# A change to a kernel

A Trainium2 kernel in Tile for eight cores. Each change is traced through the code before it is run; then its result is given, and at the end why.

## The inputs

From the reference program:

~~~python
kernel_name = 'mk_recurrent_d1_jaxref_r8_bebc3c'
~~~

The reference program's inputs, by name, type and shape, before any split over the cores:

~~~text
L0_attn_x: bfloat16 [16, 512, 128]
L0_attn_norm_gamma: bfloat16 [128]
L0_attn_norm_beta: bfloat16 [128]
L0_attn_in_w: bfloat16 [128, 512]
L0_attn_in_b: bfloat16 [512]
L0_attn_dw_w: bfloat16 [256, 7]
L0_attn_dw_b: bfloat16 [256]
L0_attn_log_decay: bfloat16 [256]
L0_attn_mix_w: bfloat16 [256, 256]
L0_attn_mix_b: bfloat16 [256]
L0_attn_out_w: bfloat16 [256, 128]
L0_attn_out_b: bfloat16 [128]
L0_ffn_Wr: bfloat16 [128, 8]
L0_ffn_Wg: bfloat16 [8, 128, 512]
L0_ffn_Wu: bfloat16 [8, 128, 512]
L0_ffn_Wd: bfloat16 [8, 512, 128]
~~~

## The kernel

This version passes the check below.

~~~python
import concourse.bass as bass
import concourse.tile as tile
from concourse import mybir
from concourse.libnrt import get_dma_mask_from_physical, logical_to_physical_core_id, PhysicalAddress
from concourse.masks import make_identity, make_upper_triangular
F32 = mybir.dt.float32
BF = mybir.dt.bfloat16
I32 = mybir.dt.int32
ACT = mybir.ActivationFunctionType
OP = mybir.AluOpType
AX = mybir.AxisListType
ET = mybir.EngineType
NE, HID, T, KC = 8, 512, 512, 7
CAP = 104
EPS = 1e-5
DSCALE = float(1.0 / (12.0 ** 0.5))
LAT = {"PE": 197, "ACT": 170, "DVE": 180, "POOL": 170}
SELF = {"PE": 0, "ACT": 120, "DVE": 127, "POOL": 105}
AHEAD = 120
LAG0 = 6
OVD = 5
class Task:
    def __init__(self, name, eng, dur, deps, fn, due, acq, rel):
        self.name, self.eng, self.dur, self.deps, self.fn = name, eng, dur, deps, fn
        self.due, self.acq, self.rel = due, acq, rel
        self.start = self.end = None
class Plan:
    def __init__(self, clocks, banks):
        self.clk, self.tasks, self.B = dict(clocks), {}, {}
        self.free = {b: 0 for b in banks}
        self.own, self.held = {}, {}
    def add(self, name, eng, dur, deps, fn, due, acq=None, rel=()):
        self.tasks[name] = Task(name, eng, dur, [d for d in deps if d], fn, due, acq, rel)
    def ready(self, x):
        r = 0
        for d in x.deps:
            y = self.tasks[d]
            if y.end is None:
                return None
            r = max(r, y.end + (SELF[y.eng] if y.eng == x.eng else LAT.get(y.eng, 0)))
        if x.acq:
            key, n, cls, cap = x.acq
            if self.held.get(cls, 0) + n > cap or len(self.free) < n:
                return None
            r = max(r, sorted(self.free.values())[n - 1])
        return r
    def solve(self):
        left = list(self.tasks.values())
        order = []
        while left:
            best = None
            cand = {}
            for x in left:
                r = self.ready(x)
                if r is None:
                    continue
                e = max(self.clk.values()) if x.eng == "ALL" else self.clk[x.eng]
                cand.setdefault(x.eng, []).append((max(r, e), x))
            for eng, c in cand.items():
                s0 = min(s for s, _ in c)
                s, x = min(((s, x) for s, x in c if s <= s0 + AHEAD), key=lambda v: (v[1].due, v[0]))
                if best is None or s < best[0]:
                    best = (s, x)
            s, x = best
            x.start, x.end = s, s + x.dur
            if x.eng == "ALL":
                for k in self.clk:
                    self.clk[k] = x.end
            else:
                self.clk[x.eng] = x.end
            if x.acq:
                key, n, cls, _ = x.acq
                bs = sorted(self.free, key=lambda b: (self.free[b], b))[:n]
                for b in bs:
                    del self.free[b]
                self.own[key] = (bs, cls)
                self.B[key] = bs
                self.held[cls] = self.held.get(cls, 0) + n
            for key in x.rel:
                bs, cls = self.own.pop(key)
                self.held[cls] -= len(bs)
                for b in bs:
                    self.free[b] = x.end + LAT.get(x.eng, 0)
            left.remove(x)
            order.append(x)
        order.sort(key=lambda x: x.start)
        return order
def input_shard_spec():
    return {"L0_attn_x": (("core_a", "core_b", "hbm"), None, None)}
def kernel(tc, ins, outs):
    groups = [list(range(8))]
    with (
        tc.sbuf_pool(name="const", bufs=1) as cp,
        tc.sbuf_pool(name="work", bufs=3) as kp,
        tc.psum_pool(name="ps", bufs=1) as pp,
    ):
        recv = cp.tile([128, 16, 512], BF, name="recv")
        with tc.collective(replica_groups=groups, sems=4, shared_outs=[recv[:]]) as cc:
            Kern(tc, ins, outs[0], cc, recv, cp, kp, pp).run()
class Kern:
    def __init__(self, tc, ins, out, cc, recv, cp, kp, pp):
        self.tc, self.nc, self.ins, self.out = tc, tc.nc, ins, out
        self.cc, self.recv, self.cp, self.kp, self.pp = cc, recv, cp, kp, pp
    def t(self, shape, dt, name):
        return self.cp.tile(shape, dt, name=name)
    def bank(self, i):
        return self.PS[:, i, :]
    def bankb(self, i):
        return self.PS[:, i, :].bitcast(BF)[:, 0:512].rearrange("p (n c) -> p n c", n=4)
    def load(self):
        nc, ins, t = self.nc, self.ins, self.t
        S, D = nc.scalar, nc.sync
        self.X = t([128, 8, 128], BF, "X")
        for s in range(2):
            (D if s == 0 else S).dma_start(out=self.X[:, 4 * s : 4 * s + 4, :], in_=ins["L0_attn_x"][s].rearrange("(p n) c -> p n c", n=4))
        def vec(nm, k, eng):
            v = t([128, k], BF, "v_" + nm)
            eng.dma_start(out=v[:], in_=ins["L0_attn_" + nm][:].rearrange("(k p) -> p k", p=128))
            return v
        self.inw = t([128, 512], BF, "inw")
        D.dma_start(out=self.inw[:], in_=ins["L0_attn_in_w"][:, :])
        self.dww = t([128, 2, KC], BF, "dww")
        S.dma_start(out=self.dww[:], in_=ins["L0_attn_dw_w"][:, :].rearrange("(m p) k -> p m k", p=128))
        self.wr = t([128, NE], BF, "wr")
        S.dma_start(out=self.wr[:], in_=ins["L0_ffn_Wr"][:, :])
        self.gam = vec("norm_gamma", 1, D)
        self.bet = vec("norm_beta", 1, D)
        self.inb = vec("in_b", 4, D)
        self.ldc = vec("log_decay", 2, D)
        self.mxw = t([128, 2, 256], BF, "mxw")
        D.dma_start(out=self.mxw[:], in_=ins["L0_attn_mix_w"][:, :].rearrange("(m p) k -> p m k", p=128))
        self.dwb = vec("dw_b", 2, D)
        self.mxb = vec("mix_b", 2, D)
        self.ouw = t([128, 2, 128], BF, "ouw")
        D.dma_start(out=self.ouw[:], in_=ins["L0_attn_out_w"][:, :].rearrange("(m p) k -> p m k", p=128))
        self.oub = t([128, 128], BF, "oub")
        D.dma_start(out=self.oub[:], in_=ins["L0_attn_out_b"][:].partition_broadcast(128))
        self.wg, self.wu, self.wd = [], [], []
        for e in range(NE):
            a, b, d = t([128, HID], BF, f"wg{e}"), t([128, HID], BF, f"wu{e}"), t([128, 4, 128], BF, f"wd{e}")
            D.dma_start(out=a[:], in_=ins["L0_ffn_Wg"][e])
            D.dma_start(out=b[:], in_=ins["L0_ffn_Wu"][e])
            D.dma_start(out=d[:], in_=ins["L0_ffn_Wd"][e].rearrange("(p k) c -> p k c", k=4))
            self.wg.append(a)
            self.wu.append(b)
            self.wd.append(d)
    def consts(self):
        nc, t = self.nc, self.t
        G, V, S = nc.gpsimd, nc.vector, nc.scalar
        self.PS = self.pp.tile([128, 8, 512], F32, name="PS")
        self.zer = t([128, 512], BF, "zer")
        V.memset(self.zer[:], 0.0)
        wm = t([128, 1], F32, "wm")
        V.memset(wm[:], 0.0)
        S.activation(wm[:], wm[:], ACT.Silu)
        self.ones = t([128, 128], BF, "ones")
        V.memset(self.ones[:], 1.0)
        self.ident = t([128, 128], BF, "ident")
        make_identity(nc, self.ident[:])
        self.tie = t([128, NE], F32, "tie")
        G.iota(self.tie[:], [[-1, NE]], base=NE, channel_multiplier=0, allow_small_or_imprecise_dtypes=True)
        self.ltri = t([128, 128], BF, "ltri")
        make_upper_triangular(nc, self.ltri[:], 1.0, diag=False)
        self.iota = t([128, CAP, NE], BF, "iota")
        G.iota(self.iota[:], [[1, CAP], [0, NE]], base=1, channel_multiplier=0, allow_small_or_imprecise_dtypes=True)
        self.accD = t([128, 8, 128], BF, "accD")
        self.st = t([128, 8, 6], F32, "st")
        self.mv = t([128, 8, 2], F32, "mv")
        self.rr = t([128, 2, 8], F32, "rr")
        self.nmr = t([128, 8], F32, "nmr")
        self.xn1 = t([128, 8, 128], BF, "xn1")
        self.xn2 = t([128, 8, 128], BF, "xn2")
        self.xT = t([128, 8, 128], BF, "xT")
        self.sr = t([128, 8, 128], BF, "sr")
        self.xo = t([128, 8, 128], BF, "xo")
        self.G = t([128, 8, CAP, NE], BF, "G")
        self.Gw = t([128, 8, NE, CAP], BF, "Gw")
        self.GT = t([CAP, NE, 8, 128], BF, "GT")
        self.vb = [t([128, 2, T + 8], BF, f"vb{s}") for s in range(2)]
        for s in range(2):
            V.memset(self.vb[s][:, :, 0:8], 0.0)
        self.diag = t([128, 2, KC, 128], BF, "diag")
        self.dwf = t([128, 2, KC], F32, "dwf")
        self.dec = t([128, 2], F32, "dec")
        self.thd = t([128, 2], F32, "thd")
        self.cbias = t([128, 2], F32, "cbias")
        self.inws = t([128, 512], BF, "inws")
        self.ub = t([128, 4], F32, "ub")
        self.ubh = t([128, 2], F32, "ubh")
        self.cs = t([128, NE], F32, "cs")
        self.ouwh = t([128, 2, 128], BF, "ouwh")
    def stats(self, s):
        V = self.nc.vector
        r = range(4 * s, 4 * s + 4)
        return [lambda n=n: V.bn_stats(self.st[:, n, :], self.X[:, n, :]) for n in r] + [
            lambda n=n: V.bn_aggr(self.mv[:, n, :], self.st[:, n, :]) for n in r]
    def rstd(self, s):
        V, t = self.nc.vector, self.t
        a = slice(4 * s, 4 * s + 4)
        var = self.mv[:, a, 1]
        ve, y, w = (t([128, 2, 4], F32, f"{k}{s}") for k in ("ve", "ynr", "wnr"))
        L = [
            lambda: V.tensor_scalar(ve[:, 0, :], var, EPS, None, OP.add),
            lambda: V.tensor_scalar(ve[:, 1, :], var, 1.0 + EPS, EPS * EPS, OP.mult, OP.add),
            lambda: V.tensor_scalar(y[:].bitcast(I32), ve[:].bitcast(I32), -0.5, 1596981241.0, OP.mult, OP.add),
        ]
        for it, (ca, cb) in enumerate(((-0.703952253, 1.681914091), (-0.5, 1.5))):
            o = self.rr[:, :, a] if it == 1 else y[:]
            L += [
                lambda ca=ca: V.scalar_tensor_tensor(w[:], y[:], ca, y[:], OP.mult, OP.mult),
                lambda: V.tensor_tensor(w[:], w[:], ve[:], OP.mult),
                lambda cb=cb, o=o: V.scalar_tensor_tensor(o, w[:], cb, y[:], OP.add, OP.mult),
            ]
        return L
    def norm2(self, s):
        V = self.nc.vector
        return [lambda n=n: V.tensor_scalar(self.xn2[:, n, :], self.X[:, n, :], self.mv[:, n, 0:1], self.rr[:, 1, n : n + 1], OP.subtract, OP.mult)
                for n in range(4 * s, 4 * s + 4)]
    def nmr_(self, s):
        a = slice(4 * s, 4 * s + 4)
        self.nc.vector.scalar_tensor_tensor(self.nmr[:, a], self.mv[:, a, 0], -1.0, self.rr[:, 0, a], OP.mult, OP.mult)
    def norm1(self, n):
        self.nc.scalar.activation(self.xn1[:, n, :], self.X[:, n, :], ACT.Identity, bias=self.nmr[:, n : n + 1], scale=self.rr[:, 0, n : n + 1])
    def resid(self, s):
        a = slice(4 * s, 4 * s + 4)
        self.nc.gpsimd.tensor_tensor(self.xo[:, a, :], self.xn1[:, a, :], self.oub[:].unsqueeze(1).to_broadcast([128, 4, 128]), OP.add)
    def raw_t(self, s):
        S, P = self.nc.scalar, self.nc.tensor
        px = self.bankb(s)
        for n in range(4):
            P.transpose(px[:, n, :], self.X[:, 4 * s + n, :], self.ident[:])
        S.copy(self.xT[:, 4 * s : 4 * s + 4, :], px)
    def prep(self):
        V, S, P = self.nc.vector, self.nc.scalar, self.nc.tensor
        ps = self.bank(7)
        for j in range(4):
            P.matmul(ps[:, j : j + 1], self.inw[:, j * 128 : (j + 1) * 128], self.bet[:, 0:1], start=True, stop=True)
        P.matmul(ps[:, 8 : 8 + NE], self.ones[:], self.wr[:], start=True, stop=True)
        S.activation(self.thd[:], self.ldc[:], ACT.Tanh, scale=0.5)
        L = [
            lambda: V.tensor_tensor(self.ub[:], ps[:, 0:4], self.inb[:], OP.add),
            lambda: V.tensor_copy(self.cs[:], ps[:, 8 : 8 + NE]),
            lambda: V.tensor_scalar(self.ubh[:], self.ub[:, 0:2], 0.5, None, OP.mult),
            lambda: V.tensor_scalar(self.dec[:], self.thd[:], 0.5, 0.5, OP.mult, OP.add),
        ]
        return L
    def diags(self, m, eng):
        if eng is self.nc.scalar:
            return [lambda k=k: eng.activation(self.diag[:, m, k, :], self.ident[:], ACT.Identity, scale=self.dwf[:, m, k : k + 1]) for k in range(KC)]
        return [lambda k=k: eng.tensor_scalar(self.diag[:, m, k, :], self.ident[:], self.dwf[:, m, k : k + 1], None, OP.mult) for k in range(KC)]
    def logits(self, s):
        P = self.nc.tensor
        self.plg = self.bank(7)[:, 64:128]
        for n in range(4 * s, 4 * s + 4):
            P.matmul(self.plg[:, n * NE : n * NE + NE], self.xT[:, n, :], self.wr[:], start=True, stop=True)
    def route_tiles(self):
        t = self.t
        sh = self.sh = [128, 8, NE]
        for k in ("lg", "lg2", "eq", "o1", "o2"):
            setattr(self, k, t(sh, F32, k))
        self.A = t(sh, BF, "A")
        self.m1, self.m2, self.q = t([128, 8], F32, "m1"), t([128, 8], F32, "m2"), t([128, 8], F32, "q")
    def route(self, s):
        V = self.nc.vector
        a = slice(4 * s, 4 * s + 4)
        sh = [128, 4, NE]
        tb = self.tie[:].unsqueeze(1).to_broadcast(sh)
        lg, lg2, eq, q = self.lg[:, a, :], self.lg2[:, a, :], self.eq[:, a, :], self.q[:, a]
        def first_max(src, m, oh):
            return [
                lambda: V.tensor_reduce(m, src, AX.X, OP.max),
                lambda: V.tensor_tensor(eq, src, m.unsqueeze(2).to_broadcast(sh), OP.is_equal),
                lambda: V.tensor_tensor(eq, eq, tb, OP.mult),
                lambda: V.tensor_reduce(q, eq, AX.X, OP.max),
                lambda: V.tensor_tensor(oh, tb, q.unsqueeze(2).to_broadcast(sh), OP.is_equal),
            ]
        o1, o2 = self.o1[:, a, :], self.o2[:, a, :]
        return ([
            lambda: V.tensor_tensor(lg, self.mv[:, a, 0].unsqueeze(2).to_broadcast(sh), self.cs[:].unsqueeze(1).to_broadcast(sh), OP.mult),
            lambda: V.tensor_tensor(lg, self.b(f"lg{s}")[:, 0:32].rearrange("p (n e) -> p n e", e=NE), lg, OP.subtract),
        ] + first_max(lg, self.m1[:, a], o1)
            + [lambda: V.scalar_tensor_tensor(lg2, o1, -3.0e38, lg, OP.mult, OP.add)]
            + first_max(lg2, self.m2[:, a], o2)
            + [lambda: V.tensor_tensor(self.A[:, a, :], o1, o2, OP.add)])
    def place_tiles(self):
        self.pm = self.t(self.sh, BF, "pm")
        self.cw = self.t(self.sh, BF, "cw")
        self.cmx = self.t([128, 2], F32, "cmx")
        self.flag = self.t([1, 1], I32, "flag")
    def onehot(self, n):
        V = self.nc.vector
        V.tensor_tensor(self.G[:, n], self.iota[:], self.pm[:, n, :].unsqueeze(1).to_broadcast([128, CAP, NE]), OP.is_equal)
    def wonehot(self, n):
        self.nc.gpsimd.tensor_tensor(self.Gw[:, n], self.G[:, n].rearrange("p j e -> p e j"), self.cw[:, n, :].unsqueeze(2).to_broadcast([128, NE, CAP]), OP.mult)
    def overflow(self, bk):
        tc, nc, t, ins = self.tc, self.nc, self.t, self.ins
        V, S, P, D, G = nc.vector, nc.scalar, nc.tensor, nc.sync, nc.gpsimd
        fv = nc.values_load(self.flag[0:1, 0:1], min_val=0, max_val=1,
                            skip_runtime_bounds_check_because="a comparison writes 0 or 1")
        cwo = t([128, 8, NE], F32, "cwo")
        cwe = t([128, 8], F32, "cwe")
        x1T = t([128, 2, 4, 128], BF, "x1T")
        acc = t([128, 8, 128], F32, "accf")
        hh = t([128, 4, T], BF, "hh")
        sl = t([128, T], BF, "slo")
        a, b, d = t([128, HID], BF, "wgo"), t([128, HID], BF, "wuo"), t([128, 4, 128], BF, "wdo")
        with tc.If(fv > 0, preferred_fallthrough_block=False):
            V.scalar_tensor_tensor(cwo[:], self.pm[:], float(CAP), self.cw[:], OP.is_gt, OP.mult)
            V.memset(acc[:], 0.0)
            for s in range(2):
                p1 = self.bankb(bk[2])
                for n in range(4):
                    P.transpose(p1[:, n, :], self.xn1[:, 4 * s + n, :], self.ident[:])
                V.tensor_copy(x1T[:, s], p1)
            with tc.For_i(0, NE) as e:
                D.dma_start(out=a[:], in_=ins["L0_ffn_Wg"][bass.ds(e, 1)].rearrange("o c h -> c (o h)"))
                D.dma_start(out=b[:], in_=ins["L0_ffn_Wu"][bass.ds(e, 1)].rearrange("o c h -> c (o h)"))
                D.dma_start(out=d[:], in_=ins["L0_ffn_Wd"][bass.ds(e, 1)].rearrange("o (p k) c -> p (o k) c", k=4))
                V.tensor_copy(cwe[:], cwo[:, :, bass.ds(e, 1)].rearrange("p n o -> p (n o)"))
                for s in range(2):
                    xr = x1T[:, s].rearrange("c n p -> c (n p)")
                    for k in range(4):
                        pg, pu = self.bank(bk[0]), self.bank(bk[1])
                        P.matmul(pg[:], a[:, k:HID:4], xr, start=True, stop=True)
                        P.matmul(pu[:], b[:, k:HID:4], xr, start=True, stop=True)
                        S.activation(sl[:], pg[:], ACT.Silu)
                        V.tensor_tensor(hh[:, k, :], pu[:], sl[:], OP.mult)
                    pe = self.bank(bk[2])
                    for n in range(4):
                        for k in range(4):
                            P.matmul(pe[:, n * 128 : n * 128 + 128], hh[:, k, n * 128 : n * 128 + 128], d[:, k, :], start=(k == 0), stop=(k == 3))
                    for n in range(4):
                        q = 4 * s + n
                        V.scalar_tensor_tensor(acc[:, q, :], pe[:, n * 128 : n * 128 + 128], cwe[:, q : q + 1], acc[:, q, :], OP.mult, OP.add)
            V.tensor_copy(self.accD[:], acc[:])
    def send(self, o, n0, n1, idx, last):
        tc, nc, cc, recv, out = self.tc, self.nc, self.cc, self.recv, self.out
        s, a, b = n0 // 4, n0 % 4, (n1 - 1) % 4 + 1
        eng = [ET.Pool, ET.SP] + ([ET.Activation] if last else [])
        for arm in tc.SwitchCoreId(eng):
            me = arm.logical % 8
            base = arm.logical - me
            phys0 = logical_to_physical_core_id(base, arm.node_id_4)
            if me:
                p0 = PhysicalAddress.from_phys(phys0 % 128, node_id=arm.node_id_4)
                cc.remote_dma(
                    recv[:, 2 * me + s, a * 128 : b * 128],
                    o[:].rearrange("p n c -> p (n c)"),
                    remote_sem=cc.sems[idx],
                    pid=p0.pnc,
                    routing_id=p0.rid,
                    dma_engine_mask=get_dma_mask_from_physical(int(arm) % 128, phys0 % 128),
                )
            else:
                ov = out[:, :, :].rearrange("q (p n) c -> p q n c", n=4)
                nc.sync.dma_start(out=ov[:, s, a:b, :], in_=o[:])
                if idx == 0:
                    cc.wait_entry_barrier(synchronizes=[recv[:]])
                inc = 0
                for r in range(1, 8):
                    pr = logical_to_physical_core_id(base + r, arm.node_id_4) % 128
                    inc += bin(get_dma_mask_from_physical(pr, phys0 % 128)).count("1")
                cc.wait_inc(cc.sems[idx], inc, acquire=[recv[:]])
                for eng, r0, r1 in ((nc.sync, 1, 5), (nc.scalar if last else nc.sync, 5, 8)):
                    eng.dma_start(
                        out=ov[:, 2 * r0 + s : 2 * r1 + s - 1 : 2, a:b, :],
                        in_=recv[:, 2 * r0 + s : 2 * r1 + s - 1 : 2, a * 128 : b * 128].rearrange("p q (n c) -> p q n c", c=128))
    def run(self):
        with self.tc.manual_schedule(engines={ET.PE, ET.Activation, ET.DVE, ET.Pool}):
            self.go()
    def warm(self, n):
        for _ in range(n):
            self.nc.tensor.matmul(self.bank(3), self.zer[:, 0:128], self.zer[:], start=True, stop=True)
    def go(self):
        V, G, S, P = self.nc.vector, self.nc.gpsimd, self.nc.scalar, self.nc.tensor
        def each(L):
            for f in L:
                f()
        self.load()
        self.consts()
        self.route_tiles()
        self.place_tiles()
        self.plg = {}
        self.warm(8)
        G.tensor_copy(self.dwf[:], self.dww[:])
        G.memset(self.accD[:], 0.0)
        gamf = self.t([128, 1], F32, "gamf")
        S.copy(gamf[:], self.gam[:])
        S.activation(self.inws[:], self.inw[:], ACT.Identity, scale=gamf[:, 0:1])
        each(self.stats(0))
        self.raw_t(0)
        self.raw_t(1)
        pre = self.prep()
        each(self.rstd(0))
        each(self.norm2(0))
        each(pre)
        self.nmr_(0)
        self.warm(2)
        self.p = Plan({"PE": 14490, "ACT": 14320, "DVE": 15250, "POOL": 12900},
                      {0: 14400, 1: 14400, 2: 0, 3: 14490, 4: 0, 5: 0, 6: 0, 7: 15250})
        self.front()
        self.experts()
        for x in self.p.solve():
            x.fn()
        self.send(self.o[3], 6, 8, 3, True)
    def b(self, key, i=0):
        return self.bank(self.p.B[key][i])
    def bb(self, key):
        return self.bankb(self.p.B[key][0])
    def front(self):
        V, G, S, P = self.nc.vector, self.nc.gpsimd, self.nc.scalar, self.nc.tensor
        t, add = self.t, self.p.add
        def one(key):
            return (key, 1, "T", 8 if key[:2] in self.early else 2)
        self.early = {"t0", "v0", "g0", "c0", "lg", "po", "t1", "v1", "g1"}
        def chain(pre, eng, durs, fns, deps, due):
            prev = deps
            for k, (d, f) in enumerate(zip(durs, fns)):
                add(f"{pre}.{k}", eng, d, prev, f, due + 0.001 * k)
                prev = [f"{pre}.{k}"]
            return prev[0]
        xnT = [t([128, T], BF, f"xnT{s}") for s in range(2)]
        tg = [t([128, 2, T], BF, f"tg{s}") for s in range(2)]
        gv = [t([128, 2, T], BF, f"gv{s}") for s in range(2)]
        sc = [t([128, 2, T], BF, f"sc{s}") for s in range(2)]
        def tr(s):
            for n in range(4):
                P.transpose(self.bb(f"t{s}")[:, n, :], self.xn2[:, 4 * s + n, :], self.ident[:])
        def trc(s):
            S.copy(xnT[s][:].rearrange("c (p n) -> c p n", n=4), self.bb(f"t{s}").rearrange("c n p -> c p n"))
        def proj(key, col, s):
            P.matmul(self.b(key), self.inws[:, col : col + 128], xnT[s][:], start=True, stop=True)
        def lgt(s):
            self.plg[s] = self.b(f"lg{s}")
            for j in range(4):
                P.matmul(self.plg[s][:, j * NE : j * NE + NE], self.xT[:, 4 * s + j, :], self.wr[:], start=True, stop=True)
        def conv(s, m, k0, k1):
            for k in range(k0, k1):
                P.matmul(self.b(f"c{s}{m}"), self.diag[:, m, k, :], self.vb[s][:, m, 2 + k : 2 + k + T], start=(k == 0), stop=False)
        def mixin(s, m):
            for q in range(2):
                P.matmul(self.b(f"c{s}{m}"), self.mxw[:, q, m * 128 : m * 128 + 128], sc[s][:, q, :], start=False, stop=(q == 1))
        def scan(s, m, h):
            w = T // 2
            c = slice(h * w, h * w + w)
            init = sc[s][:, m, w - 1 : w] if h else 0.0
            V.tensor_tensor_scan(sc[s][:, m, c], self.dec[:, m : m + 1].to_broadcast([128, w]), self.vb[s][:, m, 8 + h * w : 8 + h * w + w], init, OP.mult, OP.add)
        def gate(s, m):
            V.scalar_tensor_tensor(gv[s][:, m, :], self.b(f"c{s}{m}"), self.cbias[:, m : m + 1], tg[s][:, m, :], OP.add, OP.mult)
        def yres(s):
            P.matmul(self.b(f"y{s}"), self.ident[:], self.xo[:, 4 * s : 4 * s + 4, :].rearrange("p n c -> p (n c)"), start=True, stop=False)
        def ymm(s):
            for n in range(4):
                for m in range(2):
                    P.matmul(self.b(f"y{s}")[:, n * 128 : n * 128 + 128], gv[s][:, m, n:T:4], self.ouwh[:, m, :], start=False, stop=(n == 3 and m == 1))
        def yev(s):
            S.copy(self.sr[:, 4 * s : 4 * s + 4, :], self.b(f"y{s}").rearrange("p (n c) -> p n c", n=4))
        def pos(s):
            A = self.A[:, 4 * s : 4 * s + 4, :]
            bk = self.b(f"po{s}")
            posv = bk[:, 0:32].rearrange("p (n e) -> p n e", e=NE)
            cntv = bk[:, 32:48].rearrange("p (n e) -> p n e", e=NE)
            P.matmul(bk[:, 0:32], self.ltri[:], A.rearrange("p n e -> p (n e)"), start=True, stop=False)
            P.matmul(posv[:, 1::2, :], self.ones[:], A[:, 0::2, :], start=False, stop=True)
            P.matmul(cntv, self.ones[:], A[:, 0::2, :], start=True, stop=False)
            P.matmul(cntv, self.ones[:], A[:, 1::2, :], start=False, stop=True)
        def pmf(s):
            a = slice(4 * s, 4 * s + 4)
            V.scalar_tensor_tensor(self.pm[:, a, :], self.b(f"po{s}")[:, 0:32].rearrange("p (n e) -> p n e", e=NE), 1.0, self.A[:, a, :], OP.add, OP.mult)
        def cmx(s):
            V.tensor_reduce(self.cmx[:, s : s + 1], self.b(f"po{s}")[:, 32:48], AX.X, OP.max)
        def flag():
            V.tensor_scalar(self.flag[:], self.cmx[0:1, 0:1], self.cmx[0:1, 1:2], float(CAP), OP.max, OP.is_gt)
        w = {}
        for s in range(2):
            for k in ("df", "th", "w1", "w2"):
                w[k, s] = t([128, 4], F32, f"{k}_{s}")
        def wa(s):
            a = slice(4 * s, 4 * s + 4)
            G.tensor_tensor(w["df", s][:], self.m1[:, a], self.m2[:, a], OP.subtract)
            G.tensor_tensor(w["df", s][:], w["df", s][:], self.rr[:, 0, a], OP.mult)
        def wb(s):
            S.activation(w["th", s][:], w["df", s][:], ACT.Tanh, scale=0.5)
        def wc(s):
            a, sh = slice(4 * s, 4 * s + 4), [128, 4, NE]
            o1, o2 = self.o1[:, a, :], self.o2[:, a, :]
            G.tensor_scalar(w["w1", s][:], w["th", s][:], 0.5, 0.5, OP.mult, OP.add)
            G.tensor_scalar(w["w2", s][:], w["th", s][:], -0.5, 0.5, OP.mult, OP.add)
            G.tensor_tensor(o1, o1, w["w1", s][:].unsqueeze(2).to_broadcast(sh), OP.mult)
            G.tensor_tensor(o2, o2, w["w2", s][:].unsqueeze(2).to_broadcast(sh), OP.mult)
            G.tensor_tensor(self.cw[:, a, :], o1, o2, OP.add)
        dg0 = self.diags(0, G)
        dg1 = self.diags(1, V)
        for k in range(KC):
            add(f"dg0.{k}", "POOL", 574, [], dg0[k], -9 + 0.1 * k)
            add(f"dg1.{k}", "DVE", 163, [], dg1[k], -4 + 0.1 * k)
        add("cb", "POOL", 144, [], lambda: G.tensor_tensor(self.cbias[:], self.dwb[:], self.mxb[:], OP.add), -1)
        add("ouwh", "POOL", 812, [], lambda: G.tensor_scalar(self.ouwh[:], self.ouw[:], 0.5, None, OP.mult), 4)
        st1 = self.stats(1)
        for n in range(4):
            add(f"bs.{n}", "DVE", 202, [], st1[n], -6 + 0.1 * n)
            add(f"ba.{n}", "DVE", 75, [f"bs.{n}"], st1[4 + n], -5.5 + 0.1 * n)
        rs1 = self.rstd(1)
        r1 = chain("rstd", "DVE", [71, 71, 73] + [77] * 6, rs1, [f"ba.{n}" for n in range(4)], -5)
        n21 = self.norm2(1)
        for n in range(4):
            add(f"n2.{n}", "DVE", 223, [r1], n21[n], -4.9 + 0.1 * n)
        add("nmr1", "DVE", 73, [r1], lambda: self.nmr_(1), -2)
        for n in range(8):
            add(f"n1.{n}", "ACT", 387, ["nmr1"] if n > 3 else [], lambda n=n: self.norm1(n), (-6, -5.9, 3, 3.1, 9, 9.5, 10, 10.5)[n])
        for s in range(2):
            add(f"xo{s}", "POOL", 1105, [f"n1.{n}" for n in range(4 * s, 4 * s + 4)], lambda s=s: self.resid(s), (4.5, 14)[s])
        D = {"t": (-20, -3), "v": (-19, -2.5), "g": (-18, -2.2), "lg": (-20, -19.5), "c": (-8, 8), "sc": (-1, 6), "gt": (2, 12), "y": (4, 14)}
        for s in range(2):
            add(f"t{s}", "PE", 264, [f"n2.{n}" for n in range(4)] if s else [], lambda s=s: tr(s), D["t"][s], acq=one(f"t{s}"))
            add(f"tc{s}", "ACT", 478, [f"t{s}"], lambda s=s: trc(s), D["t"][s], rel=[f"t{s}"])
            add(f"lg{s}", "PE", 104, [], lambda s=s: lgt(s), D["lg"][s], acq=one(f"lg{s}"))
            for m in range(2):
                add(f"v{s}{m}", "PE", 263, [f"tc{s}"], lambda s=s, m=m: proj(f"v{s}{m}", 256 + 128 * m, s), D["v"][s] + .1 * m, acq=one(f"v{s}{m}"))
                add(f"vc{s}{m}", "ACT", 571, [f"v{s}{m}"], lambda s=s, m=m: S.activation(self.vb[s][:, m, 8:], self.b(f"v{s}{m}"), ACT.Identity, bias=self.ub[:, 2 + m : 3 + m]), D["v"][s] + .1 * m, rel=[f"v{s}{m}"])
                add(f"g{s}{m}", "PE", 263, [f"tc{s}"], lambda s=s, m=m: proj(f"g{s}{m}", 128 * m, s), D["g"][s] + .1 * m, acq=one(f"g{s}{m}"))
                add(f"gc{s}{m}", "ACT", 571, [f"g{s}{m}"], lambda s=s, m=m: S.activation(tg[s][:, m, :], self.b(f"g{s}{m}"), ACT.Tanh, bias=self.ubh[:, m : m + 1], scale=0.5), D["g"][s] + .1 * m, rel=[f"g{s}{m}"])
                add(f"ca{s}{m}", "PE", 4 * 263, [f"vc{s}{m}"] + [f"dg{m}.{k}" for k in range(4)], lambda s=s, m=m: conv(s, m, 0, 4), D["c"][s] + 2.5 * m, acq=one(f"c{s}{m}"))
                add(f"cb{s}{m}", "PE", 3 * 263, [f"ca{s}{m}"] + [f"dg{m}.{k}" for k in range(4, 7)], lambda s=s, m=m: conv(s, m, 4, 7), D["c"][s] + 2.5 * m)
                for h in range(2):
                    add(f"sc{s}{m}{h}", "DVE", 580, [f"vc{s}{m}", f"sc{s}{m}0" if h else None], lambda s=s, m=m, h=h: scan(s, m, h), D["sc"][s] + m + .4 * h)
                add(f"mx{s}{m}", "PE", 526, [f"cb{s}{m}", f"sc{s}01", f"sc{s}11"], lambda s=s, m=m: mixin(s, m), D["gt"][s] + 2 * m)
                add(f"gt{s}{m}", "DVE", 663, [f"mx{s}{m}", f"p1{s}", "cb"], lambda s=s, m=m: gate(s, m), D["gt"][s] + 2 * m, rel=[f"c{s}{m}"])
            add(f"p1{s}", "DVE", 335, [f"gc{s}0", f"gc{s}1"], lambda s=s: V.tensor_scalar(tg[s][:], tg[s][:], 1.0, None, OP.add), D["gt"][s] - 1)
            add(f"ya{s}", "PE", 263, [f"xo{s}", f"gt{s}1"], lambda s=s: yres(s), D["y"][s] + 2, acq=one(f"y{s}"))
            add(f"yb{s}", "PE", 528, [f"ya{s}", f"gt{s}0", f"gt{s}1", "ouwh"], lambda s=s: ymm(s), D["y"][s] + 2)
            add(f"yc{s}", "ACT", 478, [f"yb{s}"], lambda s=s: yev(s), D["y"][s] + 2, rel=[f"y{s}"])
            rt = self.route(s)
            base = (-10, 3)[s]
            lasts = [f"lg{s}"] + (["ba.3"] if s else [])
            add(f"r{s}.0", "DVE", 102, lasts[1:], rt[0], base)
            add(f"r{s}.1", "DVE", 102, [f"r{s}.0", f"lg{s}"], rt[1], base if s == 0 else -8, rel=[f"lg{s}"])
            last = f"r{s}.1"
            for k in range(2, len(rt)):
                add(f"r{s}.{k}", "DVE", 102, [last], rt[k], base + .01 * k)
                last = f"r{s}.{k}"
            add(f"po{s}", "PE", 60, [last], lambda s=s: pos(s), base, acq=one(f"po{s}"))
            add(f"pm{s}", "DVE", 102, [f"po{s}"], lambda s=s: pmf(s), base + .5)
            add(f"cx{s}", "DVE", 81, [f"po{s}", f"pm{s}"], lambda s=s: cmx(s), base + .6, rel=[f"po{s}"])
            add(f"wa{s}", "POOL", 420, [last, "nmr1" if s else None], lambda s=s: wa(s), base + .5)
            add(f"wb{s}", "ACT", 97, [f"wa{s}"], lambda s=s: wb(s), base + .5)
            add(f"wc{s}", "POOL", 1200, [f"wb{s}"], lambda s=s: wc(s), base + .5)
        add("flag", "DVE", 130, ["cx0", "cx1"], flag, 4)
        add("OV", "ALL", 700, ["flag", "wc1"] + [f"n1.{n}" for n in range(8)], lambda: self.overflow(self.p.B["ov"]), OVD, acq=("ov", 3, "T", 8), rel=["ov"])
    def experts(self):
        V, G, S, P, kp = self.nc.vector, self.nc.gpsimd, self.nc.scalar, self.nc.tensor, self.kp
        add = self.p.add
        xg, h, eo, sl = {}, {}, {}, {}
        self.sg, self.o = {}, {}
        C4 = 4 * CAP
        def gather(i):
            p, e = divmod(i, NE)
            for j in range(2):
                n = 2 * p + j
                P.matmul(self.b(f"x{i}")[:, 0:CAP], self.xn1[:, n, :], self.G[:, n, :, e], start=(j == 0), stop=(j == 1))
        def xev(i):
            xg[i] = kp.tile([128, CAP], BF, name="xg")
            S.copy(xg[i][:], self.b(f"x{i}")[:, 0:CAP])
        def up(i, j):
            w = (self.wg, self.wu)[j][i % NE]
            for k in range(4):
                P.matmul(self.b(f"u{i}", j)[:, k * CAP : k * CAP + CAP], w[:, k:HID:4], xg[i][:], start=True, stop=True)
        def silu(i):
            sl[i] = kp.tile([128, C4], BF, name="sl")
            S.activation(sl[i][:], self.b(f"u{i}", 0)[:, 0:C4], ACT.Silu)
        def mul(i):
            h[i] = kp.tile([128, C4], BF, name="h")
            V.tensor_tensor(h[i][:], self.b(f"u{i}", 1)[:, 0:C4], sl.pop(i)[:], OP.mult)
        def down(i):
            for k in range(4):
                P.matmul(self.b(f"d{i}")[0:CAP, 0:128], h[i][:, k * CAP : k * CAP + CAP], self.wd[i % NE][:, k, :], start=(k == 0), stop=(k == 3))
        def eev(i):
            eo[i] = kp.tile([CAP, 128], BF, name="eo", bufs=10)
            S.copy(eo[i][:], self.b(f"d{i}")[0:CAP, 0:128])
        def gt(i):
            p, e = divmod(i, NE)
            for j in range(2):
                for r in range(2):
                    P.transpose(self.bb(f"k{i}")[0:CAP, 2 * j + r, :], self.Gw[:, 2 * p + r, e + j, :], self.ident[:])
        def gtc(i):
            p, e = divmod(i, NE)
            V.tensor_copy(self.GT[:, e : e + 2, 2 * p : 2 * p + 2, :], self.bb(f"k{i}")[0:CAP].rearrange("p (j i) c -> p j i c", j=2))
        def scat(i):
            p, e = divmod(i, NE)
            n0 = 2 * p
            acc = self.b(f"A{p}")[:, 0:256]
            if e == 0:
                P.matmul(acc, self.ident[:], self.accD[:, n0 : n0 + 2, :].rearrange("p n c -> p (n c)"), start=True, stop=False)
            for r in range(2):
                P.matmul(acc[:, r * 128 : r * 128 + 128], self.GT[:, e, n0 + r, :], eo[i][:], start=False, stop=(e == NE - 1 and r == 1))
        def fa(p):
            self.sg[p] = self.t([128, 2, 128], BF, f"sg{p}")
            S.activation(self.sg[p][:], self.b(f"A{p}")[:, 0:256].rearrange("p (n c) -> p n c", n=2), ACT.Silu, scale=DSCALE)
        def fb(p):
            a = slice(2 * p, 2 * p + 2)
            self.o[p] = self.t([128, 2, 128], BF, f"o{p}")
            V.tensor_tensor(self.o[p][:], self.sr[:, a, :], self.sg[p][:], OP.mult)
            V.tensor_tensor(self.o[p][:], self.o[p][:], self.X[:, a, :], OP.add)
        for n in range(8):
            p = n // 2
            add(f"G{n}", "DVE", 502, [f"pm{n // 4}"], lambda n=n: self.onehot(n), (-7, 5, 13, 21)[p] + .3 * (n % 2))
            add(f"W{n}", "POOL", 1910, [f"G{n}", f"wc{n // 4}"], lambda n=n: self.wonehot(n), (0, 6, 13, 21)[p] + .3 * (n % 2))
        for i in range(4 * NE):
            p, e = divmod(i, NE)
            add(f"x{i}", "PE", 106, [f"G{2 * p}", f"G{2 * p + 1}", f"n1.{2 * p}", f"n1.{2 * p + 1}"], lambda i=i: gather(i), i - 1.3, acq=(f"x{i}", 1, "G", 1))
            add(f"xc{i}", "ACT", 138, [f"x{i}"], lambda i=i: xev(i), i - .8, rel=[f"x{i}"])
            add(f"u{i}", "PE", 212, [f"xc{i}"], lambda i=i: up(i, 0), i, acq=(f"u{i}", 2, "U", 4))
            add(f"w{i}", "PE", 212, [f"u{i}"], lambda i=i: up(i, 1), i)
            add(f"s{i}", "ACT", 398, [f"u{i}"], lambda i=i: silu(i), i)
            add(f"m{i}", "DVE", 502, [f"s{i}", f"w{i}"], lambda i=i: mul(i), i, rel=[f"u{i}"])
            add(f"d{i}", "PE", 264, [f"m{i}"], lambda i=i: down(i), i + 1.5, acq=(f"d{i}", 1, "D", 1))
            add(f"dc{i}", "ACT", 158, [f"d{i}"], lambda i=i: eev(i), i + 1.6, rel=[f"d{i}"])
            lag = LAG0 if p == 0 else 3
            if i % 2 == 0:
                add(f"k{i}", "PE", 264, [f"W{2 * p}", f"W{2 * p + 1}"], lambda i=i: gt(i), i + lag - 1.5, acq=(f"k{i}", 1, "K", 1))
                add(f"kc{i}", "DVE", 331, [f"k{i}"], lambda i=i: gtc(i), i + lag - .8, rel=[f"k{i}"])
            add(f"a{i}", "PE", 132 + (131 if e == 0 else 0), [f"dc{i}", f"kc{i - i % 2}", f"a{i - 1}" if e else ("OV" if p == 0 else None)], lambda i=i: scat(i), i + lag,
                acq=(f"A{p}", 1, "A", 1) if e == 0 else None)
            if e == NE - 1:
                add(f"fa{p}", "ACT", 264, [f"a{i}"], lambda p=p: fa(p), i + lag + .1, rel=[f"A{p}"])
                add(f"fb{p}", "DVE", 530, [f"fa{p}", f"yc{p // 2}"], lambda p=p: fb(p), i + lag + 1)
                if p < 3:
                    add(f"se{p}", "POOL", 900, [f"fb{p}"], lambda p=p: self.send(self.o[p], 2 * p, 2 * p + 2, p, False), i + lag + 2)
~~~

## The check

Each version is built for the chip and then run in the instruction-level simulator with its race detector on. The run must end, and the outputs must be finite and agree with the reference within bounds. A version can fail by a data race, a semaphore race, a deadlock, NaN or inf, wrong values, a read of memory that it has not written, or a refusal by the build. The simulator fills memory that was never written with NaN and refuses most reads of bytes that still belong to an earlier tile. Tile gives a tile its slot at its first write; tiles of one tag take their slots in the order in which the code first writes them, while other ready work may be reordered; a deadlock over slots is found when the kernel is built. The race detector takes semaphore waits and drains, with what follows from them, as order. Queue order serves between TensorE's matmuls and transposes, except in the row-tile case below; on another engine it does not order a compute instruction's write after an earlier compute instruction's read, whatever the distance. It also counts as data races, when nothing orders them, two engines on one PSUM bank and 32-partition quadrant, reads included; two matmuls from different row tiles of one tiling mode into one bank and quadrant; and two Pool instructions in which different Q7 cores both read or both write the same 16 partitions, the cores being counted from each operand's start partition. A wait on an engine's compute instruction covers its earlier compute instructions. Most reads of SBUF or PSUM bytes last written under another tensor's name are refused, padding included.

## Change 1, to the kernel above

~~~diff
--- before.py
+++ after.py
@@ -40,6 +40,8 @@
             r = max(r, y.end + (SELF[y.eng] if y.eng == x.eng else LAT.get(y.eng, 0)))
         if x.acq:
             key, n, cls, cap = x.acq
+            if cls == "T" and cap < 8 and self.held.get("A", 0):
+                cap = 1
             if self.held.get(cls, 0) + n > cap or len(self.free) < n:
                 return None
             r = max(r, sorted(self.free.values())[n - 1])
@@ -308,7 +310,7 @@
             V.scalar_tensor_tensor(cwo[:], self.pm[:], float(CAP), self.cw[:], OP.is_gt, OP.mult)
             V.memset(acc[:], 0.0)
             for s in range(2):
-                p1 = self.bankb(bk[2])
+                p1 = self.bankb(bk[0])
                 for n in range(4):
                     P.transpose(p1[:, n, :], self.xn1[:, 4 * s + n, :], self.ident[:])
                 V.tensor_copy(x1T[:, s], p1)
@@ -320,12 +322,12 @@
                 for s in range(2):
                     xr = x1T[:, s].rearrange("c n p -> c (n p)")
                     for k in range(4):
-                        pg, pu = self.bank(bk[0]), self.bank(bk[1])
+                        pg = pu = self.bank(bk[0])
                         P.matmul(pg[:], a[:, k:HID:4], xr, start=True, stop=True)
+                        S.activation(sl[:], pg[:], ACT.Silu)
                         P.matmul(pu[:], b[:, k:HID:4], xr, start=True, stop=True)
-                        S.activation(sl[:], pg[:], ACT.Silu)
                         V.tensor_tensor(hh[:, k, :], pu[:], sl[:], OP.mult)
-                    pe = self.bank(bk[2])
+                    pe = self.bank(bk[0])
                     for n in range(4):
                         for k in range(4):
                             P.matmul(pe[:, n * 128 : n * 128 + 128], hh[:, k, n * 128 : n * 128 + 128], d[:, k, :], start=(k == 0), stop=(k == 3))
@@ -392,12 +394,14 @@
         self.raw_t(1)
         pre = self.prep()
         each(self.rstd(0))
-        each(self.norm2(0))
-        each(pre)
-        self.nmr_(0)
         self.warm(2)
-        self.p = Plan({"PE": 14490, "ACT": 14320, "DVE": 15250, "POOL": 12900},
-                      {0: 14400, 1: 14400, 2: 0, 3: 14490, 4: 0, 5: 0, 6: 0, 7: 15250})
+        self.p = Plan({"PE": 14490, "ACT": 14320, "DVE": 13950, "POOL": 13000},
+                      {0: 14400, 1: 14400, 2: 0, 3: 14490, 4: 0, 5: 0, 6: 0, 7: 15400})
+        for n, f in enumerate(self.norm2(0)):
+            self.p.add(f"m2.{n}", "DVE", 223, [], f, -30 + n)
+        self.p.add("nmr0", "DVE", 73, [], lambda: self.nmr_(0), -12)
+        for n, f in enumerate(pre):
+            self.p.add(f"pre.{n}", "DVE", 73, [] if n < 2 else ["pre.0"], f, -26 + n)
         self.front()
         self.experts()
         for x in self.p.solve():
@@ -507,23 +511,23 @@
             add(f"n2.{n}", "DVE", 223, [r1], n21[n], -4.9 + 0.1 * n)
         add("nmr1", "DVE", 73, [r1], lambda: self.nmr_(1), -2)
         for n in range(8):
-            add(f"n1.{n}", "ACT", 387, ["nmr1"] if n > 3 else [], lambda n=n: self.norm1(n), (-6, -5.9, 3, 3.1, 9, 9.5, 10, 10.5)[n])
+            add(f"n1.{n}", "ACT", 387, [f"nmr{n // 4}"], lambda n=n: self.norm1(n), (-6, -5.9, 3, 3.1, 9, 9.5, 10, 10.5)[n])
         for s in range(2):
             add(f"xo{s}", "POOL", 1105, [f"n1.{n}" for n in range(4 * s, 4 * s + 4)], lambda s=s: self.resid(s), (4.5, 14)[s])
         D = {"t": (-20, -3), "v": (-19, -2.5), "g": (-18, -2.2), "lg": (-20, -19.5), "c": (-8, 8), "sc": (-1, 6), "gt": (2, 12), "y": (4, 14)}
         for s in range(2):
-            add(f"t{s}", "PE", 264, [f"n2.{n}" for n in range(4)] if s else [], lambda s=s: tr(s), D["t"][s], acq=one(f"t{s}"))
+            add(f"t{s}", "PE", 264, [f"{('m2', 'n2')[s]}.{n}" for n in range(4)], lambda s=s: tr(s), D["t"][s], acq=one(f"t{s}"))
             add(f"tc{s}", "ACT", 478, [f"t{s}"], lambda s=s: trc(s), D["t"][s], rel=[f"t{s}"])
             add(f"lg{s}", "PE", 104, [], lambda s=s: lgt(s), D["lg"][s], acq=one(f"lg{s}"))
             for m in range(2):
                 add(f"v{s}{m}", "PE", 263, [f"tc{s}"], lambda s=s, m=m: proj(f"v{s}{m}", 256 + 128 * m, s), D["v"][s] + .1 * m, acq=one(f"v{s}{m}"))
-                add(f"vc{s}{m}", "ACT", 571, [f"v{s}{m}"], lambda s=s, m=m: S.activation(self.vb[s][:, m, 8:], self.b(f"v{s}{m}"), ACT.Identity, bias=self.ub[:, 2 + m : 3 + m]), D["v"][s] + .1 * m, rel=[f"v{s}{m}"])
+                add(f"vc{s}{m}", "ACT", 571, [f"v{s}{m}", "pre.0"], lambda s=s, m=m: S.activation(self.vb[s][:, m, 8:], self.b(f"v{s}{m}"), ACT.Identity, bias=self.ub[:, 2 + m : 3 + m]), D["v"][s] + .1 * m, rel=[f"v{s}{m}"])
                 add(f"g{s}{m}", "PE", 263, [f"tc{s}"], lambda s=s, m=m: proj(f"g{s}{m}", 128 * m, s), D["g"][s] + .1 * m, acq=one(f"g{s}{m}"))
-                add(f"gc{s}{m}", "ACT", 571, [f"g{s}{m}"], lambda s=s, m=m: S.activation(tg[s][:, m, :], self.b(f"g{s}{m}"), ACT.Tanh, bias=self.ubh[:, m : m + 1], scale=0.5), D["g"][s] + .1 * m, rel=[f"g{s}{m}"])
+                add(f"gc{s}{m}", "ACT", 571, [f"g{s}{m}", "pre.2"], lambda s=s, m=m: S.activation(tg[s][:, m, :], self.b(f"g{s}{m}"), ACT.Tanh, bias=self.ubh[:, m : m + 1], scale=0.5), D["g"][s] + .1 * m, rel=[f"g{s}{m}"])
                 add(f"ca{s}{m}", "PE", 4 * 263, [f"vc{s}{m}"] + [f"dg{m}.{k}" for k in range(4)], lambda s=s, m=m: conv(s, m, 0, 4), D["c"][s] + 2.5 * m, acq=one(f"c{s}{m}"))
                 add(f"cb{s}{m}", "PE", 3 * 263, [f"ca{s}{m}"] + [f"dg{m}.{k}" for k in range(4, 7)], lambda s=s, m=m: conv(s, m, 4, 7), D["c"][s] + 2.5 * m)
                 for h in range(2):
-                    add(f"sc{s}{m}{h}", "DVE", 580, [f"vc{s}{m}", f"sc{s}{m}0" if h else None], lambda s=s, m=m, h=h: scan(s, m, h), D["sc"][s] + m + .4 * h)
+                    add(f"sc{s}{m}{h}", "DVE", 580, [f"vc{s}{m}", f"sc{s}{m}0" if h else None, "pre.3"], lambda s=s, m=m, h=h: scan(s, m, h), D["sc"][s] + m + .4 * h)
                 add(f"mx{s}{m}", "PE", 526, [f"cb{s}{m}", f"sc{s}01", f"sc{s}11"], lambda s=s, m=m: mixin(s, m), D["gt"][s] + 2 * m)
                 add(f"gt{s}{m}", "DVE", 663, [f"mx{s}{m}", f"p1{s}", "cb"], lambda s=s, m=m: gate(s, m), D["gt"][s] + 2 * m, rel=[f"c{s}{m}"])
             add(f"p1{s}", "DVE", 335, [f"gc{s}0", f"gc{s}1"], lambda s=s: V.tensor_scalar(tg[s][:], tg[s][:], 1.0, None, OP.add), D["gt"][s] - 1)
@@ -532,7 +536,7 @@
             add(f"yc{s}", "ACT", 478, [f"yb{s}"], lambda s=s: yev(s), D["y"][s] + 2, rel=[f"y{s}"])
             rt = self.route(s)
             base = (-10, 3)[s]
-            lasts = [f"lg{s}"] + (["ba.3"] if s else [])
+            lasts = [f"lg{s}", "ba.3" if s else "pre.1"]
             add(f"r{s}.0", "DVE", 102, lasts[1:], rt[0], base)
             add(f"r{s}.1", "DVE", 102, [f"r{s}.0", f"lg{s}"], rt[1], base if s == 0 else -8, rel=[f"lg{s}"])
             last = f"r{s}.1"
@@ -546,7 +550,7 @@
             add(f"wb{s}", "ACT", 97, [f"wa{s}"], lambda s=s: wb(s), base + .5)
             add(f"wc{s}", "POOL", 1200, [f"wb{s}"], lambda s=s: wc(s), base + .5)
         add("flag", "DVE", 130, ["cx0", "cx1"], flag, 4)
-        add("OV", "ALL", 700, ["flag", "wc1"] + [f"n1.{n}" for n in range(8)], lambda: self.overflow(self.p.B["ov"]), OVD, acq=("ov", 3, "T", 8), rel=["ov"])
+        add("OV", "ALL", 700, ["flag", "wc1"] + [f"n1.{n}" for n in range(8)], lambda: self.overflow(self.p.B["ov"]), OVD, acq=("ov", 1, "T", 8), rel=["ov"])
     def experts(self):
         V, G, S, P, kp = self.nc.vector, self.nc.gpsimd, self.nc.scalar, self.nc.tensor, self.kp
         add = self.p.add
@@ -559,7 +563,7 @@
                 n = 2 * p + j
                 P.matmul(self.b(f"x{i}")[:, 0:CAP], self.xn1[:, n, :], self.G[:, n, :, e], start=(j == 0), stop=(j == 1))
         def xev(i):
-            xg[i] = kp.tile([128, CAP], BF, name="xg")
+            xg[i] = kp.tile([128, CAP], BF, name="xg", bufs=5)
             S.copy(xg[i][:], self.b(f"x{i}")[:, 0:CAP])
         def up(i, j):
             w = (self.wg, self.wu)[j][i % NE]
@@ -569,13 +573,13 @@
             sl[i] = kp.tile([128, C4], BF, name="sl")
             S.activation(sl[i][:], self.b(f"u{i}", 0)[:, 0:C4], ACT.Silu)
         def mul(i):
-            h[i] = kp.tile([128, C4], BF, name="h")
+            h[i] = kp.tile([128, C4], BF, name="h", bufs=6)
             V.tensor_tensor(h[i][:], self.b(f"u{i}", 1)[:, 0:C4], sl.pop(i)[:], OP.mult)
         def down(i):
             for k in range(4):
                 P.matmul(self.b(f"d{i}")[0:CAP, 0:128], h[i][:, k * CAP : k * CAP + CAP], self.wd[i % NE][:, k, :], start=(k == 0), stop=(k == 3))
         def eev(i):
-            eo[i] = kp.tile([CAP, 128], BF, name="eo", bufs=10)
+            eo[i] = kp.tile([CAP, 128], BF, name="eo", bufs=12)
             S.copy(eo[i][:], self.b(f"d{i}")[0:CAP, 0:128])
         def gt(i):
             p, e = divmod(i, NE)
@@ -607,19 +611,19 @@
             add(f"W{n}", "POOL", 1910, [f"G{n}", f"wc{n // 4}"], lambda n=n: self.wonehot(n), (0, 6, 13, 21)[p] + .3 * (n % 2))
         for i in range(4 * NE):
             p, e = divmod(i, NE)
-            add(f"x{i}", "PE", 106, [f"G{2 * p}", f"G{2 * p + 1}", f"n1.{2 * p}", f"n1.{2 * p + 1}"], lambda i=i: gather(i), i - 1.3, acq=(f"x{i}", 1, "G", 1))
+            add(f"x{i}", "PE", 106, [f"G{2 * p}", f"G{2 * p + 1}", f"n1.{2 * p}", f"n1.{2 * p + 1}", f"w{i - 3}" if i > 2 else None], lambda i=i: gather(i), i - 1.3, acq=(f"x{i}", 1, "G", 1))
             add(f"xc{i}", "ACT", 138, [f"x{i}"], lambda i=i: xev(i), i - .8, rel=[f"x{i}"])
             add(f"u{i}", "PE", 212, [f"xc{i}"], lambda i=i: up(i, 0), i, acq=(f"u{i}", 2, "U", 4))
             add(f"w{i}", "PE", 212, [f"u{i}"], lambda i=i: up(i, 1), i)
             add(f"s{i}", "ACT", 398, [f"u{i}"], lambda i=i: silu(i), i)
-            add(f"m{i}", "DVE", 502, [f"s{i}", f"w{i}"], lambda i=i: mul(i), i, rel=[f"u{i}"])
+            add(f"m{i}", "DVE", 502, [f"s{i}", f"w{i}", f"d{i - 5}" if i > 4 else None], lambda i=i: mul(i), i, rel=[f"u{i}"])
             add(f"d{i}", "PE", 264, [f"m{i}"], lambda i=i: down(i), i + 1.5, acq=(f"d{i}", 1, "D", 1))
-            add(f"dc{i}", "ACT", 158, [f"d{i}"], lambda i=i: eev(i), i + 1.6, rel=[f"d{i}"])
+            add(f"dc{i}", "ACT", 158, [f"d{i}", f"a{i - 11}" if i > 10 else None], lambda i=i: eev(i), i + 1.6, rel=[f"d{i}"])
             lag = LAG0 if p == 0 else 3
             if i % 2 == 0:
-                add(f"k{i}", "PE", 264, [f"W{2 * p}", f"W{2 * p + 1}"], lambda i=i: gt(i), i + lag - 1.5, acq=(f"k{i}", 1, "K", 1))
+                add(f"k{i}", "PE", 264, [f"W{2 * p}", f"W{2 * p + 1}"], lambda i=i: gt(i), i + lag - 1.5, acq=(f"k{i}", 1, "T", 2))
                 add(f"kc{i}", "DVE", 331, [f"k{i}"], lambda i=i: gtc(i), i + lag - .8, rel=[f"k{i}"])
-            add(f"a{i}", "PE", 132 + (131 if e == 0 else 0), [f"dc{i}", f"kc{i - i % 2}", f"a{i - 1}" if e else ("OV" if p == 0 else None)], lambda i=i: scat(i), i + lag,
+            add(f"a{i}", "PE", 132 + (131 if e == 0 else 0), [f"dc{i}", f"kc{i - i % 2}", f"a{i - 1}" if i else "OV"], lambda i=i: scat(i), i + lag,
                 acq=(f"A{p}", 1, "A", 1) if e == 0 else None)
             if e == NE - 1:
                 add(f"fa{p}", "ACT", 264, [f"a{i}"], lambda p=p: fa(p), i + lag + .1, rel=[f"A{p}"])
~~~

### Trace

1. The diff, in order.
   - `ready`: class "T" keys with cap below 8 get `cap = 1` while an "A" bank is held.
   - `overflow`: `p1`, `pg`, `pu` and `pe` all use `bk[0]`, and the Silu moves before the second matmul.
   - `go`: `norm2(0)`, `nmr_(0)` and `pre` become tasks `m2.n`, `nmr0`, `pre.n`. The start clocks and bank 7's free time change.
   - `front`: new edges on `n1`, `t0`, `vc`, `gc`, `sc` and `r0.0`. `OV` acquires 1 bank instead of 3.
   - `experts`: `xg` bufs 5, `h` bufs 6, `eo` bufs 12. New edges on `x`, `m`, `dc`, `a`. `k` moves from class "K" to "T" with cap 2.

2. Task names. `ready` does `self.tasks[d]`, so a missing name would fail. `nmr{n // 4}` gives `nmr0` (added in `go`) and `nmr1` (added in `front`). `('m2','n2')[s]` gives `m2.0..3` and `n2.0..3`. `pre` has four entries, so `pre.0..3` exist. Expert task `m2` and `m2.0` are different strings. `w{i-3}`, `d{i-5}` and `a{i-11}` are guarded at i>2, i>4 and i>10. No name is missing or overwritten.

3. Could a moved write now be emitted after its reader, leaving NaN? The readers are taken one at a time.
   - `ub` is written by `pre.0`; `vc` lists `pre.0`, and `pre.2` and `pre.3` list it too.
   - `ubh` is written by `pre.2`, listed by `gc`. `dec` is written by `pre.3`, listed by `sc`.
   - `nmr[:, 0:4]` is written by `nmr0`, listed by `n1.0..3`.
   - `xn2[:, 0:4]` is written by `m2.*`, listed by `t0`.
   - `cs` is written by `pre.1`. `r0.0` lists it through `lasts[1:]`, but `r1.0` lists only `ba.3`.

4. Is `r1.0` able to precede `pre.1`? DVE starts at 13950. Tasks with no dependencies all have start equal to the clock, so the lowest due wins: `m2.0..3` (-30 to -27) run 13950 to 14842, `pre.0` (-26) to 14915, `pre.1` (-25) to 14988. `r1.0` needs `ba.3` at due -5.2, which needs `bs.3` at -5.7, both above -25. So `pre.1` comes first. Closed by the due values.

5. Bank 7. `prep` writes columns 0:4 and 8:16 of bank 7 before the plan, and `pre.0` and `pre.1` read them inside it. The plan does not own the bank for them; it only says `7:15400`. A task acquiring bank 7 has start at least 15400, and `order.sort` by start places it after `pre.1`, which starts at 14915. So the reads are emitted before any overwrite, and Tile's dependency tracking orders the write behind them. The real clock need not match the estimate, since only emission order matters. Closed.

6. Banks 0, 1 and 3 were used by `raw_t` and `warm` wholly before the plan, so later users come after them in emission. `warm(2)` only writes bank 3, which nobody reads before a `start=True`. Closed.

7. `overflow` on one bank. For each k: matmul into `pg`, ScalarE reads it into `sl`, TensorE overwrites the same bank, VectorE multiplies by `sl`. At k=0 the `pu` matmul follows the Silu in the text, so the value is consumed before it is replaced. At k=1 the `pg` matmul follows VectorE's read. Then `pe` follows the last read, and its four n groups run one after another, each with `start=(k == 0)`. The Trainium skill's PSUM page says `first_mm` clears bits over the bank and not data, so finished columns survive. The first block's bf16 transposes are read by `tensor_copy` before the next s. All are accesses to one tensor `PS`, which Tile serialises by bank between engines. The old order (both matmuls first) would have lost `pg`; the moved Silu closes that.

8. `OV` and its bank. `acq=("ov", 1, "T", 8)` gives `B["ov"]` one entry, and the body indexes only `bk[0]`. `OV` sets every engine's clock to its end, so later starts follow it. No index error.

9. Can `solve` stall with `best = None`? Classes at full use: G 1, U 4, D 1, A 1, leaving 1 for T; the cap of 1 while A is held matches. Hold-and-wait is tested.
   - `x` is released by `xc`, which needs nothing else. `u` is released by `m{i}`, which needs `d{i-5}`.
   - `d{11}` holds D until `dc11`, which waits for `a0`. `a0` needs `OV`, `kc0`, `dc0` and A. `OV` needs `flag`, `wc1`, `n1`, none of which needs D.
   - With A held and `c10` holding T, `gt10` needs `sc111`, hence `v11`. `v1` is in `early` with cap 8 and needs only a free bank; G comes free whenever `xc` runs, and `x{i}` is throttled by `w{i-3}`.
   - `k0` waiting behind `c00` and `c01` (held 2 above cap 1) resumes when `gt00` and `gt01` release.

10. Does `y1` lock out `c10` at cap 1? `ya1` needs `gt11`, and `yb1` needs `gt10`. A lockup requires `c11` finished with `c10` never acquired. `ca10` has due 8 against 10.5, and `vc10` comes before `vc11` (-2.5 against -2.4), so `c10` is acquired first; `mx10` also has the lower due. Under this order `ya1` does not hold T ahead of `c10`. Closed by the due values.

11. Slot reuse in `kp`.
   - `xg`: x, xc pairs are serial under G cap 1. `xc7` takes slot 2, last used by `xg[2]`; `x7` waits for `w4`. `w2` has lower due than `w4` and is ready at `u2`'s end, so it is earlier.
   - `h`: `m6` takes `h[0]`'s slot, and `d1` has finished; `d` pairs are serial under D cap 1, in due order, so `d0` has too. `m31` waits for `d26`, with `h[25]` to free.
   - `eo`: `dc12` takes `eo[0]`'s slot and waits for `a1`. The chain `a{i-1}` now covers every i, so `a0` is done. `dc31` waits for `a20`, needing `a19`.
   - `sl` stays 3 deep with at most two U pairs held.
   In each case the freeing reader is emitted first, so no build-time slot cycle appears.

12. Space grows by 3 `h` (832 B), 2 `xg` (208 B) and 2 `eo` (256 B), about 3.4 KB per partition, small. `send` order: `fb` dues rise with p, so idx 0 still goes first with its entry barrier.

13. Weighing: steps 3 to 6 leave every moved write before its reader, 9 to 11 leave no stall, and 7 keeps values. The riskiest new access is `pu` overwriting `pg`'s bank, closed by the Silu placed before it. What remains is the schedule that was not run in full. The forecast is a pass.

Verdict before the run: it passes the check (chance of passing: 86 in 100).

### Result

The version passed the check.

## Why change 1 passed

A near version deadlocked:

~~~text
concourse.bass_interp.DeadlockException: Deadlock detected!
Tile xg_446 (needed by I-447, InstTensorCopy from kernel.py::565) is waiting for a slot of tag 'xg' (without tag= or offset=, a tile's tag is its name) of pool 'work' (bufs=3); all of that tag's slots are held by xg_432, xg_436, xg_439.
If the tiles on a line above must be live at the same time, raise bufs= for their tag or give some of them another tag.
Core 0, ins I-455, InstTensorCopy from kernel.py::432 deadlocked waiting for instruction I-447, InstTensorCopy from kernel.py::565 to start in instruction I-455
[cut]
~~~

From that version to this one (the hunks that bear on the fault; 6 others are left out):

~~~diff
--- before.py
+++ after.py
@@ -562,5 +564,5 @@
                 P.matmul(self.b(f"x{i}")[:, 0:CAP], self.xn1[:, n, :], self.G[:, n, :, e], start=(j == 0), stop=(j == 1))
         def xev(i):
-            xg[i] = kp.tile([128, CAP], BF, name="xg")
+            xg[i] = kp.tile([128, CAP], BF, name="xg", bufs=5)
             S.copy(xg[i][:], self.b(f"x{i}")[:, 0:CAP])
         def up(i, j):
@@ -610,17 +612,17 @@
         for i in range(4 * NE):
             p, e = divmod(i, NE)
-            add(f"x{i}", "PE", 106, [f"G{2 * p}", f"G{2 * p + 1}", f"n1.{2 * p}", f"n1.{2 * p + 1}"], lambda i=i: gather(i), i - 1.3, acq=(f"x{i}", 1, "G", 1))
+            add(f"x{i}", "PE", 106, [f"G{2 * p}", f"G{2 * p + 1}", f"n1.{2 * p}", f"n1.{2 * p + 1}", f"w{i - 3}" if i > 2 else None], lambda i=i: gather(i), i - 1.3, acq=(f"x{i}", 1, "G", 1))
             add(f"xc{i}", "ACT", 138, [f"x{i}"], lambda i=i: xev(i), i - .8, rel=[f"x{i}"])
             add(f"u{i}", "PE", 212, [f"xc{i}"], lambda i=i: up(i, 0), i, acq=(f"u{i}", 2, "U", 4))
             add(f"w{i}", "PE", 212, [f"u{i}"], lambda i=i: up(i, 1), i)
             add(f"s{i}", "ACT", 398, [f"u{i}"], lambda i=i: silu(i), i)
-            add(f"m{i}", "DVE", 502, [f"s{i}", f"w{i}"], lambda i=i: mul(i), i, rel=[f"u{i}"])
+            add(f"m{i}", "DVE", 502, [f"s{i}", f"w{i}", f"d{i - 5}" if i > 4 else None], lambda i=i: mul(i), i, rel=[f"u{i}"])
             add(f"d{i}", "PE", 264, [f"m{i}"], lambda i=i: down(i), i + 1.5, acq=(f"d{i}", 1, "D", 1))
-            add(f"dc{i}", "ACT", 158, [f"d{i}"], lambda i=i: eev(i), i + 1.6, rel=[f"d{i}"])
+            add(f"dc{i}", "ACT", 158, [f"d{i}", f"a{i - 11}" if i > 10 else None], lambda i=i: eev(i), i + 1.6, rel=[f"d{i}"])
             lag = LAG0 if p == 0 else 3
             if i % 2 == 0:
-                add(f"k{i}", "PE", 264, [f"W{2 * p}", f"W{2 * p + 1}"], lambda i=i: gt(i), i + lag - 1.5, acq=(f"k{i}", 1, "K", 1))
+                add(f"k{i}", "PE", 264, [f"W{2 * p}", f"W{2 * p + 1}"], lambda i=i: gt(i), i + lag - 1.5, acq=(f"k{i}", 1, "T", 2))
                 add(f"kc{i}", "DVE", 331, [f"k{i}"], lambda i=i: gtc(i), i + lag - .8, rel=[f"k{i}"])
-            add(f"a{i}", "PE", 132 + (131 if e == 0 else 0), [f"dc{i}", f"kc{i - i % 2}", f"a{i - 1}" if e else ("OV" if p == 0 else None)], lambda i=i: scat(i), i + lag,
+            add(f"a{i}", "PE", 132 + (131 if e == 0 else 0), [f"dc{i}", f"kc{i - i % 2}", f"a{i - 1}" if i else "OV"], lambda i=i: scat(i), i + lag,
                 acq=(f"A{p}", 1, "A", 1) if e == 0 else None)
             if e == NE - 1:
~~~

Nothing in the bank plan counts `xg` slots. `xc{i}` releases the single "G" bank as soon as it copies, so `x{i+1}` can follow while the `u` task still waits for two "U" banks. The plan's emission order can therefore place a further `xg` copy before the matmuls that free the earlier tiles.

The near version shows this. With `bufs=3`, `xg_446` waits while `xg_432`, `xg_436` and `xg_439` hold every slot. Its copy is `S.copy(xg[i][:], ...)`. The copy at kernel.py::432, by count of the printed lines `trc`'s `S.copy(xnT[s]...)`, waits for I-447 to start. Likely the missing `up` matmuls sit on TensorE behind projections that need that `xnT` copy, closing the cycle; the message is cut before that part.

This version adds `f"w{i - 3}" if i > 2 else None` to `x{i}` and gives `xg` `bufs=5`. The fourth copy now has a free slot, and copy i needs the slot of tile i-5 only after `w{i-3}` has been planned. The rule that a tile waits for a slot of its tag comes from the message.

The kernel first printed had three slots and no such edge; only its particular planned order protected it. The `m` to `d{i - 5}` and `dc` to `a{i - 11}` edges bound `h` and `eo` likewise; no run shows those failing.

On a chip. No chip run of this version is shown, and a pass in the simulator leaves that open.

The trace in hindsight. Step 11 decided it: it tied `xc7` to `w4` and so to the freed `xg[2]`. It used due values to place `w2` before `w4`, which no direct edge states.

Step 9 is false in "held 2 above cap 1". `a0` acquires "A" only after `kc0`, so no "A" bank is held while `k0` waits and its cap is 2; it is refused because 2 + 1 exceeds 2. The stall still clears when a "T" bank is released.

Step 13 picked the shared `pg`/`pu` bank as riskiest, while the near run points to the `xg` slots of step 11. Step 10 rested on due values. The pass settles the slot and planner-stall doubts for this schedule.

To carry over. When a planned order changes around a pool tag that the planner does not count, check that each new tile's slot is freed by a reader that an explicit edge places earlier, and compare that edge's distance with `bufs`.
